# A change to a kernel

A Trainium2 kernel in raw Bass for eight cores. Each change is traced through the code before it is run; then its result is given, and at the end why.

## The inputs

From the reference program:

~~~python
kernel_name = 'mk_flamingo_gated_d1_seqx_r4_c58f4e'
~~~

The reference program's inputs, by name, type and shape, before any split over the cores:

~~~text
x: float32 [4, 1024, 256]
ctx_1024: float32 [4, 77, 256]
mask_BxS2_ff1: float32 [4, 77]
g_xattn: float32 [1]
g_ffn: float32 [1]
L0_xattn_wq: float32 [256, 256]
L0_xattn_wk: float32 [256, 256]
L0_xattn_wv: float32 [256, 256]
L0_xattn_ln_gamma: float32 [256]
L0_xattn_ln_beta: float32 [256]
L0_xattn_dense_w: float32 [256, 256]
L0_xattn_dense_b: float32 [256]
L0_ffn_wqkv: float32 [2, 256, 1536]
L0_ffn_q_scale: float32 [2, 64]
L0_ffn_k_scale: float32 [2, 64]
L0_ffn_wo: float32 [2, 512, 256]
L0_ffn_ln_g: float32 [2, 256]
L0_ffn_ln_b: float32 [2, 256]
L0_ffn_w1: float32 [2, 256, 1364]
L0_ffn_b1: float32 [2, 1364]
L0_ffn_w2: float32 [2, 682, 256]
L0_ffn_b2: float32 [2, 256]
~~~

## The kernel

This version passes the check below. Parts that the changes do not touch are left out, as marked.

~~~python
from contextlib import ExitStack
import numpy as np
import concourse.bass as bass
from concourse import mybir
from concourse.alu_op_type import AluOpType as ALU
ACT = mybir.ActivationFunctionType
AX = mybir.AxisListType
F32 = mybir.dt.float32
BF16 = mybir.dt.bfloat16
F32R = mybir.dt.float32r
P = 128
D = 256
DC = D // P
NB, S = 4, 1024
CTX = 77
LAYERS = 2
EPS5, EPS6 = 1e-5, 1e-6
XH, XD = 16, 16
XHC = P // XD
KVC = P + XHC
ROWS_OF_HEAD = S * XD // D
QT = S // P
H, HD = 8, 64
INNER = H * HD
HP = H // 2
HID = 682
MC = 114
NM = -(-HID // MC)
MW = [MC] * (NM - 1) + [HID - MC * (NM - 1)]
AW = DC * 3 * INNER + HP * D
MASKED = -1e30
NCORES = 8
T = 6
OWN = T - 1
FIRST_OUT = OWN * P
SECOND_AT = S - T * P
XHN = T * P // ROWS_OF_HEAD
# ... lines 38 to 44 left out
def position_tables(first_token):
    half = np.arange(0, HD, 2, dtype=np.float32)
    inv = (np.float32(1.0) / np.float32(10000.0) ** (half / np.float32(HD))).astype(np.float32)
# ... lines 48 to 50 left out
    base = ((half + np.float32(0.4 * HD)) / np.float32(1.4 * HD)).astype(np.float32)
    power = ((t - S // 2) / np.float32(64.0)).astype(np.float32)
    scale = (base[None, :] ** power[:, None]).astype(np.float32)
    scale = np.concatenate([scale, scale], -1)
    cos, sin = np.cos(freqs), np.sin(freqs)
    sign = np.concatenate([np.ones(HD // 2), -np.ones(HD // 2)]).astype(np.float32)
    t4 = np.stack([np.stack([cos * scale, sin * scale * sign], 1),
                   np.stack([cos / scale, sin / scale * sign], 1)], 1).astype(np.float32)
    return np.ascontiguousarray(t4.reshape(T, P, 2, 2, HD).transpose(1, 0, 2, 3, 4))
def masks(second):
    q, k = np.arange(P)[:, None], np.arange(P)[None, :]
    m = np.zeros((P, 2, 2, P), np.float32)
    m[:, :, 0] = np.where(k < q, MASKED, 0.0)[:, None]
    m[:, :, 1] = np.where(k > q, MASKED, 0.0)[:, None]
    if not second:
        m[:, 0, 0] = MASKED
# ... lines 67 to 74 left out
ROW_W = ROW["qk_scale"] + LAYERS * 2 * HD
COL = {"q_gamma": 0, "q_beta": DC, "mask": 2 * DC, "halo": 2 * DC + 1, "ln": 2 * DC + 2}
COL["b1"] = COL["ln"] + LAYERS * 2 * DC
COL_W = COL["b1"] + LAYERS * 2 * NM
def program(nc, ctx_in, x_seq, x_own, xw_in, dw, rows_in, cols_in, kv_rows_in, wqkv, wo, w1, w2,
            tables_in, masks_in, blocks_in, ident_in, out):
    ctx = ExitStack()
    with ctx:
        place = {"": -(-nc.sbuf_base // 64) * 64}
        def sb(name, shape, dt=F32, over=None, skip=0):
            words = int(np.prod(shape[1:])) * (2 if dt == BF16 else 4) // 4
            place[name] = place[over] + 4 * skip if over else place[""]
            if not over:
                place[""] += -(-words * 4 // 32) * 32
            return nc.alloc_sbuf_tensor_at(name, shape, dt, offset=place[name])
        def sem(name):
            return ctx.enter_context(nc.semaphore(name))
        def sems(names):
            return [sem(n) for n in names.split()]
# ... lines 94 to 100 stand in the diff
        attn_hi_sb = sb("attn_hi_sb", [P, AW], F32R)
        attn_lo_sb = sb("attn_lo_sb", [P, AW], F32R)
        attn_w = sb("attn_w", [P, AW], over="attn_lo_sb")
        w1_hi, w1_lo = (sb(n, [P, DC * 2 * HID], F32R) for n in ("w1_hi", "w1_lo"))
        w1_flat = sb("w1_flat", [P, DC * 2 * HID], over="w1_lo")
        w2_s = [sb(n, [MC, NM, D], F32R) for n in ("w2_hi", "w2_lo")]
        w2_in = sb("w2_in", [MC, NM, D], over="w2_lo")
        def attn_views(w):
            return (w[:, 0:DC * 3 * INNER].rearrange("p (c n) -> p c n", c=DC),
                    w[:, DC * 3 * INNER:AW].rearrange("p (c n) -> p c n", c=HP))
        def w1_view(w):
            return w[:, :].rearrange("p (c n) -> p c n", c=DC)
        wqkv_in, wo_in = attn_views(attn_w)
        wqkv_s, wo_s = zip(attn_views(attn_hi_sb), attn_views(attn_lo_sb))
        w1_in, w1_s = w1_view(w1_flat), (w1_view(w1_hi), w1_view(w1_lo))
        tab = sb("tab", [P, LAYERS, T, 2, 2, HD])
        mask_sb = sb("mask_sb", [P, 2, 2, P], BF16)
        XW = T * P + 2
        xT = sb("xT", [P, 2, DC, XW], F32R)
        probs = sb("probs", [P, 2, 4, 2 * P])
        pT = sb("pT", [P, 2, 4, 2, P])
        kH = sb("kH", [P, HP, T, P], F32R)
        spare = sb("spare", [P, HP * T * P])
        kL = sb("kL", [P, HP, T, P], F32R)
        values = sb("values", [P, T, INNER])
        sq = sb("sq", [P, 2, INNER])
        ssum = sb("ssum", [P, 2 * H])
        rn = sb("rn", [P, 2, 2 * H])
# ... lines 129 to 136 stand in the diff
        oraw = sb("oraw", [P, HP, P], over="spare", skip=INNER)
        onorm = sb("onorm", [P, HP, P])
        oT = sb("oT", [P, 2, HP, P], F32R)
        NMAX = GMAX * P
        shifted = sb("shifted", [P, T, P])
        fst = sb("fst", [P, GMAX, 2, 6])
        fmv = sb("fmv", [P, GMAX, 2])
        fve = sb("fve", [P, GMAX])
        frs = sb("frs", [P, GMAX])
        hn = sb("hn", [P, GMAX, D])
        hnT = sb("hnT", [P, DC, NMAX], over="rot")
        hnTh = sb("hnTh", [P, DC, NMAX], F32R, over="rot", skip=DC * NMAX)
        hnTl = sb("hnTl", [P, DC, NMAX], F32R, over="sq")
        hid = sb("hid", [P, NM, NMAX], over="values", skip=INNER)
        hidl = sb("hidl", [P, NM, NMAX], F32R, over="hid")
        hidh = sb("hidh", [P, NM, NMAX], F32R, over="probs")
        gel = sb("gel", [P, 2, NMAX], over="probs", skip=NM * NMAX)
        minus_half = sb("minus_half", [P, 8])
        ones = sb("ones", [P, P])
        ps = [ctx.enter_context(nc.psum_tensor(f"ps{i}", [P, 512], F32)) for i in range(8)]
# ... lines 157 to 168 left out
        xn = sb("xn", [P, XG, D], over="probs")
        xnT = sb("xnT", [P, 2, 2, DC, 2 * P], over="probs", skip=XG * D)
# ... lines 171 to 186 left out
        d_ctx, d_xw, d_rows, d_cols, d_own, d_dense, d_blocks, d_small, d_attn_w, d_output_w, d_tab, d_ffn_w, d_out = sems(
            "d_ctx d_xw d_rows d_cols d_own d_dense d_blocks d_small d_attn_w d_output_w d_tab d_ffn_w d_out")
        d_xq = sems("d_xq0 d_xq1")
        d_shifted = [sem(f"d_shifted{t}") for t in range(T)]
        consts_set, vp_ones, column_zeroed, tanh_done, folded, tab_ready = sems(
            "consts_set vp_ones column_zeroed tanh_done folded tab_ready")
        attn_hi, attn_lo, attn_lo_pool, w1_rounded, w1_split, w2_rounded, w2_split = sems(
            "attn_hi attn_lo attn_lo_pool w1_rounded w1_split w2_rounded w2_split")
        ctxT_ps, ctxT_ready, ctx_projected, ctx_stats, ctx_moments, ctx_var, ctx_rstd, ctx_normed, ctx_features = sems(
            "ctxT_ps ctxT_ready ctx_projected ctx_stats ctx_moments ctx_var ctx_rstd ctx_normed ctx_features")
        key_values_ps, key_values_ready = sems("key_values_ps key_values_ready")
        st_done, mv_done, ve_done, rs_done, std_inverted, normed = (
            {t: sem(f"{t}_{w}") for t in NORM_TILES}
            for w in ("stats", "moments", "var", "rstd", "std_inverted", "normed"))
        beta_added, xT_ps, xT_ready, queries_ps, xqT_ps, relu_ready, qprime_ready, attended = sems(
            "beta_added xT_ps xT_ready queries_ps xqT_ps relu_ready qprime_ready attended")
        z_sums_ready, z_ready, att_ready, attT_ps, attT_ready, dense_done, y_centred, x1_ready, x_ready = sems(
            "z_sums_ready z_ready att_ready attT_ps attT_ready dense_done y_centred x1_ready x_ready")
        halo_normed, ones_set, x1_gated = sems("halo_normed ones_set x1_gated")
        hT_ps, hT_ready, hTlo_ready, v_proj, k_proj, q_proj, v_ready = sems(
            "hT_ps hT_ready hTlo_ready v_proj k_proj q_proj v_ready")
        k_squared, k_summed, k_clipped, k_inverted = sems("k_squared k_summed k_clipped k_inverted")
# ... lines 209 to 216 stand in the diff
            "ffn_stats ffn_moments ffn_var ffn_rstd hn_ready hnT_ps hnT_ready hnT_hi hnT_lo0 hnT_lo1")
        expanded, gelu_ready, hid_ready, hid_hi, hid_lo, contracted, b2_added, summed_out = sems(
            "expanded gelu_ready hid_ready hid_hi hid_lo contracted b2_added summed_out")
        block = ctx.enter_context(nc.Block())
        HALF_SPLIT = ((0, 0), (0, 1), (1, 0))
        def f32(ap):
            return ap.bitcast(F32)
        def attn_parts():
            return [tuple(w[:, :, i * INNER:(i + 1) * INNER] for w in (wqkv_in, *wqkv_s)) for i in range(3)]\
                + [(wo_in, *wo_s)]
        def kv_before(l, t):
            return t if l == 0 else T + t - 1
        def q_before(l, t):
            return l * OWN + t - 1
        def first_tile(l):
            return 0 if l == 0 else 1
        def row(name, width, at=0, parts=P):
# ... lines 234 to 249 left out
            return ps[(2, 6)[k] + i]
        def xqT_bank(k, i):
            return ps[(0, 2)[k] + i]
        def y_bank(t):
            return ps[(0, 1, 2, 3, 7, 4)[t]][:, 0:D]
        def group_width(g):
            return len(GROUPS[g]) * P
        def hnT_bank(g, c):
            return ps[6][:, c * group_width(g):(c + 1) * group_width(g)] if g == 0 else ps[5 - c][:, 0:group_width(g)]
        def hidden_bank(g, m, part):
            if g == 0:
                return ps[(5, 4, 0, 1, 2, 3)[m]][:, part * group_width(g):(part + 1) * group_width(g)]
            return ps[2 * (m % 2) + part][:, 0:group_width(g)]
        def output_bank(t):
# ... lines 264 to 269 stand in the diff
            sp.dma_start(xq[:, 0:XG, :], x_view[:, 0:XG, :]).then_inc(d_xq[0], 16)
            sp.dma_start(ident[:, :], ident_in).then_inc(d_ctx, 16)
            sp.dma_start(ctx_sb[:, :], ctx_in).then_inc(d_ctx, 16)
            sp.dma_start(xw[:, :, :], xw_in).then_inc(d_xw, 16)
            sp.dma_start(xq[:, XG:QT, :], x_view[:, XG:QT, :]).then_inc(d_xq[1], 16)
            sp.dma_start(cols[:, :], cols_in).then_inc(d_cols, 16)
            sp.dma_start(kv_rows[:, :, :], kv_rows_in.partition_broadcast(CTX)).then_inc(d_rows, 16)
            sp.dma_start(rows[:, :], rows_in.partition_broadcast(P)).then_inc(d_rows, 16)
            sp.dma_start(blocks[:, :, :], blocks_in).then_inc(d_blocks, 16)
            sp.dma_start(dw_sb[:, :, :], dw.rearrange("(c p) n -> p c n", p=P)).then_inc(d_dense, 16)
            sp.dma_start(state[:, :, :], x_own.rearrange("(w p) d -> p w d", p=P)).then_inc(d_own, 16)
            def load_qkv_weights(l):
                sp.dma_start(wqkv_in, wqkv[l].rearrange("(c p) n -> p c n", p=P)).then_inc(d_attn_w, 16)
            def load_output_weights(l):
# ... lines 284 to 289 left out
            def load_shifted(l, t):
                half = slice(P, D)
# ... lines 292 to 299 left out
            sp.dma_start(tab[:, 0, :, :, :, :], tables_in).then_inc(d_tab, 16)
# ... lines 301 to 303 left out
                    load_shifted(l, t)
                    if t == T - 3 and l + 1 < LAYERS:
                        sp.wait_ge(q_proj, q_before(l, T - 1) + 1)
                        load_qkv_weights(l + 1)
                if l + 1 < LAYERS:
                    load_output_weights(l + 1)
                    sp.wait_ge(x_ready, T + OWN * (l + 1))
                    load_ffn_weights(l + 1)
            out_view = out.rearrange("(w p) d -> p w d", p=P)
            for t in range(1, T):
                sp.wait_ge(summed_out, t)
                sp.dma_start(out_view[:, t - 1, :], x1[:, t, :]).then_inc(d_out, 16)
            sp.wait_ge(d_out, 16 * OWN)
# ... lines 317 to 323 stand in the diff
            pool.wait_ge(consts_set, 1)
            def inverse_std(t, k, done):
                pool.wait_ge(ve_done[t], k + 1)
                pool.tensor_tensor(rs_of[t, k][:, :], ve_of[t, k][:, :], minus_half[:, 0:NORM_TILES[t][0]], ALU.pow)\
                    .then_inc(done, 1)
            def rstd_and_shift(t, k):
                inverse_std(t, k, std_inverted[t])
                pool.wait_ge(std_inverted[t], k + 1)
                pool.tensor_tensor(nm_of[t, k][:, :], nm_of[t, k][:, :], rs_of[t, k][:, :], ALU.mult)\
                    .then_inc(rs_done[t], 1)
            rstd_and_shift("lnx", 0)
            rstd_and_shift("lnx", 1)
            rstd_and_shift("lnq", 0)
# ... lines 337 to 341 left out
            for t in range(T):
                pool.tensor_tensor(state[:, t, :], state[:, t, :], bT[:, :], ALU.add).then_inc(beta_added, 1)
# ... lines 344 to 354 left out
            def invert_norms(t, n, half, clipped, inverted):
                c = slice(half * H, half * H + H)
                pool.wait_ge(clipped, n + 1)
                pool.tensor_tensor(rn[:, t % 2, c], ssum[:, c], minus_half[:, 0:H], ALU.pow).then_inc(inverted, 1)
            def invert_k(l, t):
                invert_norms(t, kv_before(l, t), 0, k_clipped, k_inverted)
            def invert_q(l, t):
                invert_norms(t, q_before(l, t), 1, q_clipped, q_inverted)
            def rotate_keys(l, t):
# ... lines 364 to 366 left out
                src = khat[:, :].rearrange("p (h d) -> p h d", h=H)
                pool.tensor_tensor(rot[:, 1, 0, :].rearrange("p (h d) -> p h d", h=H), src,
                                   tab[:, l, t:t + 1, 1, 0, :].to_broadcast((P, H, HD)), ALU.mult)
                dst = rot[:, 1, 1, :].rearrange("p (h a e) -> p h a e", h=H, a=2)
                src = khat[:, :].rearrange("p (h a e) -> p h a e", h=H, a=2)
                for a in range(2):
                    ins = pool.tensor_tensor(
                        dst[:, :, 1 - a, :], src[:, :, a, :],
                        tab[:, l, t:t + 1, 1, 1, a * 32:a * 32 + 32].to_broadcast((P, H, 32)), ALU.mult)
                ins.then_inc(k_prod, 1)
            def split_w1(l, piece, pieces):
                width = DC * 2 * HID // pieces
                part = slice(piece * width, (piece + 1) * width)
                pool.wait_ge(d_ffn_w, (l + 1) * 16 * 3)
                pool.tensor_tensor(w1_hi[:, part], w1_flat[:, part], ones[:, 0:1].to_broadcast((P, width)), ALU.mult)\
                    .then_inc(w1_rounded, 1)
                pool.wait_ge(w1_rounded, l * pieces + piece + 1)
                pool.tensor_tensor(w1_lo[:, part], w1_flat[:, part], f32(w1_hi[:, part]), ALU.subtract)\
                    .then_inc(w1_split, 1)
            def split_w2(l):
                parts = ((slice(0, MC), slice(0, NM - 1)), (slice(0, MW[-1]), slice(NM - 1, NM)))
                for r, m in parts:
                    width = (m.stop - m.start) * D
                    pool.tensor_tensor(w2_s[0][r, m, :].rearrange("p m n -> p (m n)"),
                                       w2_in[r, m, :].rearrange("p m n -> p (m n)"),
                                       ones[r, 0:1].to_broadcast((r.stop, width)), ALU.mult).then_inc(w2_rounded, 1)
# ... lines 393 to 404 left out
            def add_b2(l, g):
                for t in GROUPS[g]:
# ... lines 407 to 409 left out
                    pool.tensor_tensor(state[:, t, :], state[:, t, :], row("b2", D, l * D), ALU.add).then_inc(b2_added, 1)
# ... lines 411 to 450 left out
        def _(act):
            act.wait_ge(ctxT_ps, 1)
            act.activation(ctxT[:, :, 0:CTX], ps[5][:, 0:D].rearrange("p (c t) -> p c t", c=DC)[:, :, 0:CTX],
                           ACT.Copy).then_inc(ctxT_ready, 1)
            def normalise(t, k, src, dst):
                for j in range(NORM_TILES[t][0]):
                    act.wait_ge(rs_done[t], k + 1)
                    act.activation(dst(j), src(j), ACT.Identity, bias=nm_of[t, k][:, j:j + 1],
                                   scale=rs_of[t, k][:, j:j + 1]).then_inc(normed[t], 1)
            def x_in(k):
                normalise("lnx", k, lambda j: xq[:, XG * k + j, :], lambda j: xn[:, j, :])
                for i in range(2):
                    act.wait_ge(xT_ps, 2 * k + i + 1)
                    act.activation(xnT[:, k, i, :, :], xT_bank(k, i)[:, :].rearrange("p (c t) -> p c t", c=DC), ACT.Copy)\
# ... lines 465 to 467 left out
            def q_out(k):
                for i in range(2):
                    act.wait_ge(xqT_ps, 2 * k + i + 1)
                    act.wait_ge(d_cols, 16)
                    a0 = (2 * k + i) * 2 * P // XD
                    for c in range(DC):
                        act.activation(reluT[:, c, :, :, a0:a0 + 2 * P // XD],
                                       xqT_bank(k, i)[:, c * D:(c + 1) * D].rearrange("p (a i m) -> p m i a", i=2, m=QT),
                                       ACT.Relu, bias=col("q_beta", c), scale=col("q_gamma", c)).then_inc(relu_ready, 1)
            def round_attn(l):
                act.wait_ge(d_attn_w, (l + 1) * 16)
                for loaded, hi, _ in attn_parts()[0:3]:
                    act.activation(hi, loaded, ACT.Copy).then_inc(attn_hi, 1)
            def round_output(l):
                act.wait_ge(d_output_w, (l + 1) * 16)
                for loaded, hi, _ in attn_parts()[3:4]:
# ... lines 484 to 489 stand in the diff
                q_in(k)
                q_out(k)
            round_attn(0)
            round_output(0)
            for n in range(XHN // 4):
                act.wait_ge(attT_ps, n + 1)
                act.activation(attT[:, :, 4 * n:4 * n + 4, :],
                               ps[4 + n][:, :].rearrange("p (h i a) -> p i h a", h=4, i=2), ACT.Copy).then_inc(attT_ready, 1)
            def inner_input(k):
                for j in range(YG):
                    t = k * YG + j
                    act.wait_ge(rs_done["lnf"], k + 1)
                    ins = act.activation(state[:, t, :], x1[:, t, :], ACT.Identity, bias=nm_of["lnf", k][:, j:j + 1],
                                         scale=rs_of["lnf", k][:, j:j + 1])
                    if t == 0:
                        ins.then_inc(halo_normed, 1)
                        act.wait_ge(halo_normed, 1)
                        ins = act.activation(state[:, t, :], state[:, t, :], ACT.Copy, scale=col("halo"))
                    ins.then_inc(x_ready, 1)
            def copy_hT(l, t):
                act.wait_ge(hT_ps, kv_before(l, t) + 1)
                act.activation(xT[:, 0, :, 1 + t * P:1 + (t + 1) * P], ps[6][:, 0:D].rearrange("p (c t) -> p c t", c=DC),
                               ACT.Copy).then_inc(hT_ready, 1)
# ... lines 513 to 518 left out
                n = q_before(l, t)
                act.wait_ge(q_summed, n)
                act.wait_ge(q_prod, n + 1)
                act.activation(sq[:, 1, :], ps[4][:, :], ACT.Square).then_inc(q_squared, 1)
            def copy_v(l, t):
                act.wait_ge(v_proj, kv_before(l, t) + 1)
                act.activation(values[:, value_slot(l, t), :], v_bank(t)[:, :], ACT.Copy).then_inc(v_ready, 1)
            def round_q(l, t):
                act.wait_ge(qT_ps, q_before(l, t) + 1)
                act.activation(qS[:, 0, :, :], ps[4][:, :].rearrange("p (h t) -> p h t", h=HP), ACT.Copy).then_inc(q_hi, 1)
            def round_k(l, t):
                act.wait_ge(kT_ps, kv_before(l, t) + 1)
                act.activation(kH[:, :, t, :], kT_bank(t)[:, :].rearrange("p (h t) -> p h t", h=HP), ACT.Copy)\
# ... lines 532 to 544 stand in the diff
                act.wait_ge(pv_done, 2 * n)
                for i in range(2):
                    ins = act.activation(pT[:, a, 2 * i:2 * i + 2, :, :],
                                         ps[2 * a + i][:, :].rearrange("p (h b q) -> p h b q", h=2, b=2), ACT.Copy)
                ins.then_inc((pTA_ready, pTB_ready)[a], 1)
            def copy_o(l, t):
                n = q_before(l, t)
                act.wait_ge(pv_done, 2 * n + 2)
                act.wait_ge(on_ready, n)
                act.activation(oraw[:, :, :], ps[7][:, :].rearrange("p (h t) -> p h t", h=HP), ACT.Copy).then_inc(o_copied, 1)
            def step(l, t):
                if t > 1:
                    copy_o(l, t - 1)
                exps(l, t, 0)
# ... lines 559 to 569 left out
            def copy_hnT(l, g):
                act.wait_ge(expanded, (l * NG + g) * 2 * NM)
                for c in range(DC):
                    act.wait_ge(hnT_ps, (l * NG + g) * DC + (DC if g == 0 else c + 1))
                    act.activation(hnT[:, c, 0:group_width(g)], hnT_bank(g, c), ACT.Identity,
                                   bias=col("ln", l * 2 * DC + DC + c), scale=col("ln", l * 2 * DC + c)).then_inc(hnT_ready, 1)
            def gelu(l, g, m):
                act.wait_ge(expanded, (l * NG + g) * 2 * NM + 2 * m + (2 if g == 0 else 1))
                act.wait_ge(hid_ready, (l * NG + g) * NM + (m - 1 if m else 0))
                act.activation(gel[0:MW[m], m % 2, 0:group_width(g)], hidden_bank(g, m, 0)[0:MW[m]], ACT.Gelu,
                               bias=col("b1", l * 2 * NM + NM + m, parts=MW[m])).then_inc(gelu_ready, 1)
# ... lines 581 to 587 left out
            for l in range(LAYERS):
# ... lines 589 to 612 left out
                act.wait_ge(pv_done, 2 * q_before(l, T - 1) + 1)
# ... lines 614 to 630 left out
        def _(pe):
            pe.wait_ge(d_ctx, 32)
            for c in range(DC):
                mm = pe.transpose(ps[5][:, c * P:c * P + CTX], ctx_sb[:, c * P:(c + 1) * P], ident[0:CTX, 0:CTX])
# ... lines 635 to 647 left out
            def transposes_x(k):
                for i in range(2):
                    for jj in range(2):
                        pe.wait_ge(normed["lnx"], XG * k + 2 * i + jj + 1)
                        for c in range(DC):
                            mm = pe.transpose(xT_bank(k, i)[:, c * D + jj * P:c * D + (jj + 1) * P],
                                              xn[:, 2 * i + jj, c * P:(c + 1) * P], ident[:, :])
# ... lines 655 to 664 left out
            def transposes_q(k):
                for i in range(2):
                    for jj in range(2):
                        pe.wait_ge(normed["lnq"], XG * k + 2 * i + jj + 1)
                        for c in range(DC):
                            mm = pe.transpose(xqT_bank(k, i)[:, c * D + jj * P:c * D + (jj + 1) * P],
                                              qn[:, 2 * i + jj, c * P:(c + 1) * P], ident[:, :])
# ... lines 672 to 682 left out
            def transposes_att():
                pe.wait_ge(att_ready, QT)
                for h in range(XHN):
                    mm = pe.transpose(ps[4 + h // 4][:, h % 4 * P:(h % 4 + 1) * P],
                                      att[:, h, :, :].rearrange("p m e -> p (m e)"), ident[:, :])
                    if h % 4 == 3:
                        mm.then_inc(attT_ps, 1)
            def dense():
                heads = P // ROWS_OF_HEAD
                for t in range(T):
# ... lines 693 to 695 left out
                    for c in range(DC):
                        mm = pe.matmul(y_bank(t),
                                       attT[:, c, t * heads:(t + 1) * heads, :].rearrange("p h a -> p (h a)"),
                                       dw_sb[:, c, :], start=(c == 0), stop=False)
                    pe.wait_ge(ones_set, 1)
                    mm = pe.matmul(y_bank(t), ones[0:1, :], row("dense_b", D, parts=1), start=False, stop=True)
                    mm.then_inc(dense_done, 1)
            transposes_x(0)
            queries(0)
            transposes_x(1)
            project_context()
            queries(1)
            transposes_q(0)
            transposes_q(1)
            key_values()
            pe.wait_ge(key_values_ready, 1)
            attend(0)
# ... lines 713 to 719 stand in the diff
                    pe.wait_ge(after, count)
                for c in range(DC):
                    mm = pe.transpose(ps[6][:, c * P:(c + 1) * P], state[:, t, c * P:(c + 1) * P], ident[:, :])
                mm.then_inc(hT_ps, 1)
            def project(l, t, i, bank, done):
                pe.wait_ge(hTlo_ready, kv_before(l, t) + 1)
                for c in range(DC):
                    at = t * P + 1 - c
                    for n, (a, b) in enumerate(HALF_SPLIT):
                        mm = pe.matmul(bank[:, :], xT[:, a, c, at:at + P], wqkv_s[b][:, c, i * INNER:(i + 1) * INNER],
                                       start=(c == n == 0), stop=(c == DC - 1 and n == 2))
                mm.then_inc(done, 1)
            def project_q(l, t):
# ... lines 733 to 737 left out
            def transpose_rotated(l, i, bank, done):
                for hp in range(HP):
                    for a in range(2):
                        mm = pe.matmul(bank[:, hp * P:(hp + 1) * P], rot[:, i, a, hp * P:(hp + 1) * P],
                                       ident[:, :], start=(a == 0), stop=(a == 1), is_transpose=True)
                mm.then_inc(done, 1)
            def transpose_q(l, t):
                pe.wait_ge(q_prod, q_before(l, t) + 1)
                pe.wait_ge(q_squared, q_before(l, t) + 1)
                transpose_rotated(l, 0, ps[4], qT_ps)
            def transpose_k(l, t):
                pe.wait_ge(k_prod, kv_before(l, t) + 1)
                transpose_rotated(l, 1, kT_bank(t), kT_ps)
# ... lines 751 to 759 stand in the diff
                    pe.wait_ge(k_hi, kv_before(l, t) + 1)
                    pe.wait_ge(k_lo, kv_before(l, t) + 1)
                for j in range(2):
# ... lines 763 to 775 stand in the diff
                mm.then_inc(pT_ps, 1)
            def weigh(l, t, a):
                n = q_before(l, t)
                pe.wait_ge((pTA_ready, pTB_ready)[a], n + 1)
                pe.wait_ge(o_copied, n)
                if a == 0:
                    pe.wait_ge(v_ready, kv_before(l, t) + 1)
                for j in range(2):
                    hp = 2 * a + j
                    for b in range(2):
                        for half in range(2):
                            h = 2 * hp + half
                            mm = pe.matmul(ps[7][half * HD:(half + 1) * HD, hp * P:(hp + 1) * P],
                                           values[:, value_slot(l, t - 1 + b), h * HD:(h + 1) * HD],
                                           pT[:, a, 2 * half + j, b, :], start=(b == 0), stop=(b == 1))
                mm.then_inc(pv_done, 1)
            def spread_linv(l, t):
                pe.wait_ge(linv_wide_ready, q_before(l, t) + 1)
                for hp in range(HP):
                    mm = pe.transpose(linv_bank(t)[:, hp * P:(hp + 1) * P],
                                      linv_wide[:, hp * P:(hp + 1) * P], ident[:, :])
# ... lines 797 to 832 left out
            def transpose_hn(l, g):
                if g:
                    pe.wait_ge(hid_ready, (l * NG + g - 1) * NM + 2)
                for c in range(DC):
                    for j, t in enumerate(GROUPS[g]):
                        pe.wait_ge(hn_ready, q_before(l, t) + 1)
                        mm = pe.transpose(hnT_bank(g, c)[:, j * P:(j + 1) * P], hn[:, j, c * P:(c + 1) * P], ident[:, :])
                    mm.then_inc(hnT_ps, 1)
            def expand(l, g, m):
# ... lines 842 to 844 left out
                for part, off in ((0, HID), (1, 0)):
                    bank = hidden_bank(g, m, part)
                    for c in range(DC):
                        pe.wait_ge((hnT_lo0, hnT_lo1)[c], base + 1)
                        w = slice(off + m * MC, off + m * MC + MW[m])
# ... lines 850 to 935 left out
        def _(dve):
            dve.memset(ones[:, :], 1.0).then_inc(ones_set, 1)
            dve.memset(vp[:, :, P:KVC], 1.0).then_inc(vp_ones, 1)
            def stats(t, k, src, eps):
# ... lines 940 to 946 left out
                dve.tensor_scalar(nm_of[t, k][:, :], mv_of[t, k][:, :, 0], -1.0, None, ALU.mult)
                dve.tensor_scalar(ve_of[t, k][:, :], mv_of[t, k][:, :, 1], eps, None, ALU.add).then_inc(ve_done[t], 1)
# ... lines 949 to 954 left out
            def context_stats():
# ... lines 956 to 962 left out
                dve.tensor_scalar(cve[:, :], cmv[:, :, 1], EPS6, None, ALU.add).then_inc(ctx_var, 1)
            def context_features():
# ... lines 965 to 967 left out
                for i in range(2):
                    dve.tensor_scalar(kvh[:, i, :], ps[4][0:CTX, i * D:(i + 1) * D], cmv[:, i, 0:1], crs[:, i:i + 1],
                                      ALU.subtract, ALU.mult).then_inc(ctx_normed, 1)
                dve.wait_ge(ctx_normed, 2)
                dve.tensor_tensor(kvh[:, :, :], kvh[:, :, :], kv_rows[:, 0:1, :].to_broadcast((CTX, 2, D)), ALU.mult)\
                   .then_inc(ctx_normed, 1)
                dve.wait_ge(ctx_normed, 3)
                dve.tensor_tensor(kvh[:, :, :], kvh[:, :, :], kv_rows[:, 1:2, :].to_broadcast((CTX, 2, D)), ALU.add)\
                   .then_inc(ctx_normed, 1)
                dve.wait_ge(ctx_normed, 4)
                dve.tensor_scalar(kp[:, :], kvh[:, 0, :], 0.0, EPS6, ALU.max, ALU.add).then_inc(ctx_normed, 1)
                dve.wait_ge(ctx_normed, 5)
                em = col("mask", parts=CTX)
                dve.tensor_scalar(kp[:, :], kp[:, :], em, None, ALU.mult).then_inc(ctx_features, 1)
                dve.wait_ge(vp_ones, 1)
                dve.tensor_scalar(vp[:, :, 0:P], kvh[:, 1, :].rearrange("p (c e) -> p c e", c=DC), em, None, ALU.mult)\
                   .then_inc(ctx_features, 1)
            def mask_key_values():
                dve.wait_ge(key_values_ps, 1)
                dve.wait_ge(d_blocks, 16)
                dve.tensor_tensor(kvs[:, :, :], ps[5][:, 0:DC * KVC].rearrange("p (c n) -> p c n", c=DC),
                                  blocks[:, :, :], ALU.mult).then_inc(key_values_ready, 1)
            def add_eps(s):
                dve.wait_ge(relu_ready, 2 * 4)
                dve.tensor_scalar(qTs[:, :, XG * s:XG * s + XG, :],
                                  reluT[:, :, XG * s:XG * s + XG, :, :].rearrange("p c m i a -> p c m (i a)"),
                                  EPS6, None, ALU.add).then_inc(qprime_ready, 1)
            def divide(s):
                def heads(j):
                    return ps[4 + j][:, 0:DC * KVC].rearrange("p (c n) -> p c n", c=DC)
                own = [min(XHC, XHN - c * XHC) for c in range(DC)]
                for j in range(XG):
                    n = XG * s + j
                    dve.wait_ge(attended, n + 1)
                    for c in range(DC):
                        ins = dve.tensor_scalar(zinv[:, n, c * XHC:c * XHC + own[c]], heads(j)[:, c, P:P + own[c]], EPS6, None,
                                                ALU.add)
                    ins.then_inc(z_sums_ready, 1)
# ... lines 1006 to 1008 left out
                    for c in range(DC):
                        ins = dve.tensor_tensor(
                            att[:, c * XHC:c * XHC + own[c], n, :],
                            heads(j)[:, c, 0:own[c] * XD].rearrange("p (h e) -> p h e", h=own[c]),
                            zinv[:, n, c * XHC:c * XHC + own[c]].unsqueeze(2).to_broadcast((P, own[c], XD)), ALU.mult)
                    ins.then_inc(att_ready, 1)
# ... lines 1015 to 1017 left out
            def centre(k):
                for j in range(YG):
                    t = k * YG + j
                    dve.scalar_tensor_tensor(out=x1[:, t, :], in0=y_bank(t), scalar=mv_of["lno", k][:, j, 0:1], in1=gT[:, :],
                                             op0=ALU.subtract, op1=ALU.mult).then_inc(y_centred, 1)
            def residual(k):
                dve.wait_ge(beta_added, T)
                dve.wait_ge(rs_done["lno"], k + 1)
                dve.wait_ge(y_centred, (k + 1) * YG)
                for j in range(YG):
                    t = k * YG + j
                    dve.scalar_tensor_tensor(out=x1[:, t, :], in0=x1[:, t, :], scalar=rs_of["lno", k][:, j:j + 1],
                                             in1=state[:, t, :], op0=ALU.mult, op1=ALU.add).then_inc(x1_ready, 1)
                dve.wait_ge(x1_ready, (k + 1) * YG)
                stats("lnf", k, lambda j: x1[:, k * YG + j, :], EPS5)
            def scale_tables(l):
                dve.wait_ge(d_tab, 16)
# ... lines 1035 to 1042 stand in the diff
            q_stats(0)
            context_stats()
            dve.wait_ge(tanh_done, 1)
            dve.tensor_scalar(gT[:, :], row("gamma", D), tanh_g[:, 0:1], None, ALU.mult)
            dve.tensor_scalar(bT[:, :], row("beta", D), tanh_g[:, 0:1], None, ALU.mult).then_inc(folded, 1)
            q_stats(1)
            context_features()
            mask_key_values()
            add_eps(0)
            add_eps(1)
            divide(0)
            divide(1)
            scale_tables(1)
            scale_tables(0)
            def split_hT(l, t):
                n = kv_before(l, t)
                dve.wait_ge(hT_ready, n + 1)
                part = slice(1 + t * P, 1 + (t + 1) * P)
                dve.tensor_tensor(xT[:, 1, :, part], ps[6][:, 0:D].rearrange("p (c t) -> p c t", c=DC),
                                  f32(xT[:, 0, :, part]), ALU.subtract).then_inc(hTlo_ready, 1)
# ... lines 1063 to 1068 left out
            def sum_squares(l, n, half, squared, summed, clipped):
                c = slice(half * H, half * H + H)
                dve.wait_ge(squared, n + 1)
                dve.tensor_reduce(ssum[:, c], sq[:, half, :].rearrange("p (h d) -> p h d", h=H), AX.X, ALU.add)\
                   .then_inc(summed, 1)
                dve.wait_ge(summed, n + 1)
                dve.wait_ge((k_inverted, q_inverted)[half], n)
                dve.tensor_scalar(ssum[:, c], ssum[:, c], 1e-24, (1.0, 1.0 / 64.0)[half], ALU.max, ALU.mult)\
# ... lines 1077 to 1081 left out
            def rotate(l, t, i, src, done):
                dve.tensor_tensor(rot[:, i, 0, :].rearrange("p (h d) -> p h d", h=H), src.rearrange("p (h d) -> p h d", h=H),
                                  tab[:, l, t:t + 1, i, 0, :].to_broadcast((P, H, HD)), ALU.mult)
                dst = rot[:, i, 1, :].rearrange("p (h a e) -> p h a e", h=H, a=2)
                src = src.rearrange("p (h a e) -> p h a e", h=H, a=2)
                for a in range(2):
                    ins = dve.tensor_tensor(
                        dst[:, :, 1 - a, :], src[:, :, a, :],
                        tab[:, l, t:t + 1, i, 1, a * 32:a * 32 + 32].to_broadcast((P, H, 32)), ALU.mult)
                ins.then_inc(done, 1)
# ... lines 1092 to 1099 left out
            def normalise_keys(l, t):
                n = kv_before(l, t)
                dve.wait_ge(k_inverted, n + 1)
                dve.wait_ge(k_prod, n)
                dve.tensor_tensor(khat[:, :].rearrange("p (h d) -> p h d", h=H),
                                  k_bank(t)[:, :].rearrange("p (h d) -> p h d", h=H),
                                  rn[:, t % 2, 0:H].unsqueeze(2).to_broadcast((P, H, HD)), ALU.mult).then_inc(khat_ready, 1)
            def split_q(l, t):
                dve.wait_ge(q_hi, q_before(l, t) + 1)
                dve.tensor_tensor(qS[:, 1, :, :], ps[4][:, :].rearrange("p (h t) -> p h t", h=HP), f32(qS[:, 0, :, :]),
                                  ALU.subtract).then_inc(q_lo, 1)
            def split_k(l, t):
                dve.wait_ge(k_hi, kv_before(l, t) + 1)
                dve.tensor_tensor(kL[:, :, t, :], kT_bank(t)[:, :].rearrange("p (h t) -> p h t", h=HP), f32(kH[:, :, t, :]),
# ... lines 1114 to 1128 stand in the diff
            def invert_sums(l, t):
                n = q_before(l, t)
                dve.wait_ge(exped, 8 * n + 8)
                dve.reciprocal(linv[:, :], lsum[:, t % 2, :]).then_inc(linv_ready, 1)
                dve.wait_ge(linv_ready, n + 1)
                dve.wait_ge(linv_spread, n)
                dve.tensor_copy(linv_wide[:, :].rearrange("p (h d) -> p h d", h=H),
                                linv[:, :].unsqueeze(2).to_broadcast((P, H, HD))).then_inc(linv_wide_ready, 1)
            def normalise_o(l, t):
                n = q_before(l, t)
                dve.wait_ge(linv_spread, n + 1)
                dve.wait_ge(o_copied, n + 1)
                dve.tensor_tensor(onorm[:, :, :], oraw[:, :, :],
                                  linv_bank(t)[:, :].rearrange("p (h t) -> p h t", h=HP), ALU.mult).then_inc(on_ready, 1)
# ... lines 1143 to 1150 left out
            def group_var(l, g):
# ... lines 1152 to 1156 left out
                dve.tensor_scalar(fve[:, 0:n], fmv[:, 0:n, 1], EPS5, None, ALU.add).then_inc(ffn_var, 1)
            def group_apply(l, g):
# ... lines 1159 to 1161 left out
                for j, t in enumerate(GROUPS[g]):
                    dve.tensor_scalar(hn[:, j, 0:P], state[:, t, 0:P], fmv[:, j, 0:1], frs[:, j:j + 1],
                                      ALU.subtract, ALU.mult)
                    dve.tensor_scalar(hn[:, j, P:D], shifted[:, t, :], fmv[:, j, 0:1], frs[:, j:j + 1],
                                      ALU.subtract, ALU.mult).then_inc(hn_ready, 1)
# ... lines 1167 to 1197 left out
            def gate(l, g, m):
# ... lines 1199 to 1202 left out
                dve.scalar_tensor_tensor(out=hid[0:MW[m], m, 0:width], in0=hidden_bank(g, m, 1)[0:MW[m]],
                                         scalar=col("b1", l * 2 * NM + m, parts=MW[m]), in1=gel[0:MW[m], m % 2, 0:width],
                                         op0=ALU.add, op1=ALU.mult).then_inc(hid_ready, 1)
                dve.wait_ge(hid_ready, base * NM + m + 1)
                dve.tensor_copy(hidh[0:MW[m], m, 0:width], hid[0:MW[m], m, 0:width]).then_inc(hid_hi, 1)
            def add_output(l, t):
                n = q_before(l, t)
                if l + 1 < LAYERS:
                    dve.wait_ge(b2_added, n + 1)
                    dve.wait_ge(contracted, n + 1)
                    dve.tensor_tensor(state[:, t, :], output_bank(t), state[:, t, :], ALU.add).then_inc(x_ready, 1)
                else:
                    dve.wait_ge(x1_gated, t)
                    dve.wait_ge(contracted, n + 1)
                    dve.scalar_tensor_tensor(out=x1[:, t, :], in0=output_bank(t), scalar=tanh_g[:, 1:2],
                                             in1=x1[:, t, :], op0=ALU.mult, op1=ALU.add).then_inc(summed_out, 1)
            def gate_state(l, t):
                dve.wait_ge(b2_added, q_before(l, t) + 1)
                dve.scalar_tensor_tensor(out=x1[:, t, :], in0=state[:, t, :], scalar=tanh_g[:, 1:2], in1=x1[:, t, :],
                                         op0=ALU.mult, op1=ALU.add).then_inc(x1_gated, 1)
# ... lines 1223 to 1306 left out
def kernel(x, ctx_1024, mask_BxS2_ff1, g_xattn, g_ffn, L0_xattn_wq, L0_xattn_wk, L0_xattn_wv, L0_xattn_ln_gamma,
# ... lines 1308 to 1311 left out
    x, context, mask = np.asarray(x), np.asarray(ctx_1024), np.asarray(mask_BxS2_ff1)
# ... lines 1313 to 1323 left out
    shared = {"dw": np.asarray(L0_xattn_dense_w), "rows": rows, "wqkv": np.asarray(L0_ffn_wqkv), "wo": np.asarray(L0_ffn_wo),
              "w1": np.asarray(L0_ffn_w1), "w2": np.asarray(L0_ffn_w2), "blocks": block_diagonal(),
              "ident": np.eye(P, dtype=np.float32)}
    in_maps = []
    for core in range(NCORES):
        b, second = divmod(core, 2)
        first_head = SECOND_AT // ROWS_OF_HEAD if second else XH - P // ROWS_OF_HEAD
        heads = [(first_head + h) % XH for h in range(XH)]
        def by_head(a):
            parts = a.reshape(a.shape[:-1] + (XH, XD))
            return np.concatenate([parts[..., h, :] for h in heads], -1)
# ... lines 1335 to 1337 left out
        own = x[b, SECOND_AT:] if second else np.concatenate([np.zeros((P, D), np.float32), x[b, :OWN * P]])
        in_maps.append(shared | {
            "ctx": context[b], "x_seq": x[b], "x_own": own,
            "xw": xw.reshape(DC, P, 3 * D).transpose(1, 0, 2),
            "cols": np.concatenate([columns(gamma_h, P), columns(beta_h, P), columns(mask[b], CTX), halo, *ln_cols, *b1_cols], 1),
# ... lines 1343 to 1348 left out
    names = ("ctx", "x_seq", "x_own", "xw", "dw", "rows", "cols", "kv_rows", "wqkv", "wo", "w1", "w2",
             "tables", "masks", "blocks", "ident")
# ... lines 1351 to 1357 left out
~~~

## The check

Each version is built for the chip and then run in the instruction-level simulator with its race detector on. The run must end, and the outputs must be finite and agree with the reference within bounds. A version can fail by a data race, a semaphore race, a deadlock, NaN or inf, wrong values, a read of memory that it has not written, or a refusal by the build. The simulator fills memory that was never written with NaN and refuses most reads of bytes that still belong to an earlier tile.

## Change 1, to the kernel above

~~~diff
--- before.py
+++ after.py
@@ -94,7 +94,6 @@
         state = sb("state", [P, T, D])
         x1 = sb("x1", [P, T, D])
         ident = sb("ident", [P, P])
-        identb = sb("identb", [P, P], BF16)
         rows = sb("rows", [P, ROW_W])
         cols = sb("cols", [P, COL_W])
         tanh_g = sb("tanh_g", [P, 2])
@@ -129,8 +128,7 @@
         khat = sb("khat", [P, INNER])
         rot = sb("rot", [P, 2, 2, INNER])
         qS = sb("qS", [P, 2, HP, P], F32R)
-        negmax = sb("negmax", [P, 2, H])
-        rowmax = sb("rowmax", [P, 2, H])
+        minus_max = sb("minus_max", [P, 2, H])
         lsum = sb("lsum", [P, 2, H])
         linv = sb("linv", [P, H])
         linv_wide = sb("linv_wide", [P, INNER], over="spare")
@@ -209,8 +207,8 @@
         q_squared, q_summed, q_clipped, q_inverted = sems("q_squared q_summed q_clipped q_inverted")
         q_prod, khat_ready, k_prod, qT_ps, kT_ps, q_hi, q_lo, k_hi, k_lo = sems(
             "q_prod khat_ready k_prod qT_ps kT_ps q_hi q_lo k_hi k_lo")
-        scored, maxed, bias_ready, exped, pT_ps, pTA_ready, pTB_ready, pv_done = sems(
-            "scored maxed bias_ready exped pT_ps pTA_ready pTB_ready pv_done")
+        mask_ready, scored, maxed, exped, pT_ps, pTA_ready, pTB_ready, pv_done = sems(
+            "mask_ready scored maxed exped pT_ps pTA_ready pTB_ready pv_done")
         linv_ready, linv_wide_ready, linv_spread, o_copied, on_ready, oT_ready, oTlo_ready, wo_done, x_attn = sems(
             "linv_ready linv_wide_ready linv_spread o_copied on_ready oT_ready oTlo_ready wo_done x_attn")
         ffn_stats, ffn_moments, ffn_var, ffn_rstd, hn_ready, hnT_ps, hnT_ready, hnT_hi, hnT_lo0, hnT_lo1 = sems(
@@ -264,6 +262,10 @@
             return ps[{1: 7, 2: 6, 3: 7, 4: 0, 5: 1}[t]][:, 0:D]
         def value_slot(l, t):
             return t if l == 0 else max(t - 1, 0)
+        def head_of(a, i):
+            return 4 * a + 2 * (i % 2) + i // 2
+        def score_of(a, i):
+            return ps[2 * a + i // 2][:, i % 2 * D:(i % 2 + 1) * D]
         @block.sync
         def _(sp):
             x_view = x_seq.rearrange("(w p) d -> p w d", p=P)
@@ -317,7 +319,6 @@
         @block.gpsimd
         def _(pool):
             pool.dma_start(mask_sb[:, :, :, :], masks_in).then_inc(d_small, 16)
-            pool.dma_start(identb[:, :], ident_in).then_inc(d_small, 16)
             pool.memset(f32(xT[:, 0, 1, 0:1]), 0.0)
             pool.memset(f32(xT[:, 1, 1, 0:1]), 0.0).then_inc(column_zeroed, 1)
             pool.memset(minus_half[:, :], -0.5).then_inc(consts_set, 1)
@@ -484,6 +485,8 @@
                     act.activation(hi, loaded, ACT.Copy).then_inc(attn_hi, 1)
             x_in(0)
             x_in(1)
+            act.wait_ge(d_small, 16)
+            act.activation(mask_sb[:, :, :, :], mask_sb[:, :, :, :], ACT.Copy, scale=-1.0).then_inc(mask_ready, 1)
             act.wait_ge(d_rows, 32)
             act.activation(tanh_g[:, :], row("gates", 2), ACT.Tanh).then_inc(tanh_done, 1)
             for k in range(2):
@@ -532,13 +535,11 @@
                    .then_inc(k_hi, 1)
             def exps(l, t, a):
                 n = q_before(l, t)
-                act.wait_ge(pT_ps, 2 * n)
                 for i in range(4):
-                    h = 4 * a + 2 * (i % 2) + i // 2
-                    act.wait_ge(bias_ready, 4 * n + 2 * a + i // 2 + 1)
-                    act.activation(probs[:, a, i, :], ps[2 * a + i // 2][:, (i % 2) * D:(i % 2 + 1) * D], ACT.Exp,
-                                   scale=rn[:, t % 2, H + h:H + h + 1], bias=negmax[:, t % 2, h:h + 1],
-                                   accum_out=lsum[:, t % 2, h:h + 1]).then_inc(exped, 1)
+                    h = head_of(a, i)
+                    act.wait_ge(maxed, 8 * n + 4 * a + i + 1)
+                    act.activation(probs[:, a, i, :], probs[:, a, i, :], ACT.Exp, scale=-1.0,
+                                   bias=minus_max[:, t % 2, h:h + 1], accum_out=lsum[:, t % 2, h:h + 1]).then_inc(exped, 1)
             def copy_pT(l, t, a):
                 n = q_before(l, t)
                 act.wait_ge(pT_ps, 2 * n + a + 1)
@@ -713,7 +714,6 @@
             attend(1)
             transposes_att()
             dense()
-            pe.wait_ge(d_small, 32)
             def transpose_h(l, t, after, count):
                 pe.wait_ge(x_ready, inputs_ready(l, t))
                 if count:
@@ -751,9 +751,6 @@
             def score(l, t, a):
                 n = q_before(l, t)
                 pe.wait_ge((pTA_ready, pTB_ready)[a], n)
-                mask = mask_sb[:, min(t - 1, 1):min(t - 1, 1) + 1, :, :].rearrange("p x b k -> p x (b k)")
-                for i in range(2):
-                    pe.matmul(ps[2 * a + i][:, :], identb[:, :], mask.to_broadcast((P, 2, D)), start=True, stop=False)
                 if a == 0:
                     pe.wait_ge(q_hi, n + 1)
                     pe.wait_ge(q_lo, n + 1)
@@ -763,13 +760,15 @@
                     for part, (b, keys) in enumerate(((0, kH), (1, kH), (0, kL))):
                         for i in range(2):
                             own = slice(HD * i, HD * i + HD)
-                            mm = pe.matmul(ps[2 * a + i][:, j * D:(j + 1) * D], qS[own, b, 2 * a + j, :],
-                                           keys[own, 2 * a + j, t - 1:t + 1, :], start=False, stop=(j == 1 and part == 2))
+                            mm = pe.matmul(score_of(a, 2 * i + j), qS[own, b, 2 * a + j, :],
+                                           keys[own, 2 * a + j, t - 1:t + 1, :], start=(part == 0), stop=(part == 2))
                             if j == 1 and part == 2:
                                 mm.then_inc(scored, 1)
             def transpose_p(l, t, a):
+                n = q_before(l, t)
                 for i in range(4):
-                    pe.wait_ge(exped, 8 * q_before(l, t) + 4 * a + 2 * (i // 2) + 2)
+                    pe.wait_ge(maxed, 8 * n + 4 * a + 2 * (i // 2) + 2)
+                    pe.wait_ge(exped, 8 * n + 4 * a + i + 1)
                     for b in range(2):
                         c = (2 * (i % 2) + b) * P
                         mm = pe.transpose(ps[2 * a + i // 2][:, c:c + P], probs[:, a, i, b * P:(b + 1) * P], ident[:, :])
@@ -1035,8 +1034,9 @@
                 for i in range(2):
                     scale = row("qk_scale", HD, (l * 2 + i) * HD).unsqueeze(1)
                     for a in range(2):
-                        ins = dve.tensor_tensor(tab[:, l, :, i, a, :], tab[:, 0, :, i, a, :],
-                                                scale.to_broadcast((P, T, HD)), ALU.mult)
+                        ins = dve.scalar_tensor_tensor(out=tab[:, l, :, i, a, :], in0=tab[:, 0, :, i, a, :],
+                                                       scalar=(-1.0, 1.0)[i], in1=scale.to_broadcast((P, T, HD)),
+                                                       op0=ALU.mult, op1=ALU.mult)
                 ins.then_inc(tab_ready, 1)
             x_stats(0)
             x_stats(1)
@@ -1114,15 +1114,15 @@
                                   ALU.subtract).then_inc(k_lo, 1)
             def row_max(l, t, a):
                 n = q_before(l, t)
-                for i in range(2):
-                    heads = slice(4 * a + i, 4 * a + i + 3, 2)
-                    dve.wait_ge(scored, 4 * n + 2 * a + i + 1)
-                    dve.tensor_reduce(rowmax[:, t % 2, heads], ps[2 * a + i][:, :].rearrange("p (j k) -> p j k", j=2),
-                                      AX.X, ALU.max, negate=True).then_inc(maxed, 1)
-                    dve.wait_ge(maxed, 4 * n + 2 * a + i + 1)
-                    dve.wait_ge(q_inverted, n + 1)
-                    dve.tensor_tensor(negmax[:, t % 2, heads], rowmax[:, t % 2, heads],
-                                      rn[:, t % 2, H + heads.start:H + heads.stop:2], ALU.mult).then_inc(bias_ready, 1)
+                dve.wait_ge(q_inverted, n + 1)
+                dve.wait_ge(mask_ready, 1)
+                mask = mask_sb[:, min(t - 1, 1), :, :].rearrange("p b k -> p (b k)")
+                for i in range(4):
+                    h = head_of(a, i)
+                    dve.wait_ge(scored, 4 * n + 2 * a + i // 2 + 1)
+                    dve.tensor_tensor_reduce(out=probs[:, a, i, :], in0=score_of(a, i), in1=mask,
+                                             scale=rn[:, t % 2, H + h:H + h + 1], scalar=-MASKED, op0=ALU.add, op1=ALU.min,
+                                             accum_out=minus_max[:, t % 2, h:h + 1]).then_inc(maxed, 1)
             def add_to_state(l, t):
                 dve.wait_ge(wo_done, q_before(l, t) + 1)
                 dve.tensor_tensor(state[:, t, :], ps[6][:, 0:D], state[:, t, :], ALU.add).then_inc(x_attn, 1)
~~~

### Trace

1. The hunks in order:
 - `identb` goes from SBUF. `negmax` and `rowmax` become one `minus_max` [P,2,H].
 - `bias_ready` goes and `mask_ready` is added.
 - `head_of(a, i)` and `score_of(a, i)` are added as index helpers.
 - On Pool, the `identb` DMA goes, so `d_small` loses 16.
 - On ACT, `mask_sb` is multiplied by -1 in place after `d_small` 16.
 - `exps` reads and rewrites `probs` instead of reading PSUM. It waits on `maxed` and drops its waits on `pT_ps` and `bias_ready`.
 - On PE, the `d_small` 32 wait and the mask matmuls go. Score matmuls get their own `start`. `transpose_p` waits on `maxed` and `exped`.
 - `scale_tables` multiplies the query tables by -1.
 - `row_max` becomes four `tensor_tensor_reduce` per a, writing `probs` and `minus_max`.

2. Space and names. The bf16 `identb` saves 256 bytes per partition and one [P,2,H] buffer goes, so the total shrinks. The overlays name `spare`, `rot`, `sq`, `values`, `probs` and `attn_lo_sb`, none of which changes size. The printed uses of the removed names are removed with them.

3. Does the sign come out right? `scale_tables` uses `(-1.0, 1.0)[i]`. Queries use i=0 (`transpose_rotated(l, 0, ps[4], qT_ps)`) and keys use index 1 in `rotate_keys`. Both a=0 (cos) and a=1 (sin) of the query are negated, so the score is -s. The call order is `scale_tables(1)` then `scale_tables(0)`, so layer 1 still reads the unscaled `tab[:, 0]` and nothing is negated twice. Query norms are squared before the tables are applied. The new call has SBUF inputs, an immediate scalar and the same [P,T,HD] shapes, so the operands suit the Vector engine.

4. Mask values. The DMA gives 0 or about -1e30 in bf16; ACT makes it 0 or +1e30. `act.wait_ge(d_small, 16)` matches the one printed DMA left on that semaphore. The former total of 32 was mask plus `identb`, which agrees. The first DVE read follows `dve.wait_ge(mask_ready, 1)`, and there is no later writer. `ACT.Copy` with a `scale` is already printed for the halo, and the Trainium skill's ScalarE page gives func(scale*in+bias). `mask_sb[:, min(t - 1, 1), :, :]` flattens to [P,256], previous keys then current ones, matching `keys[own, 2 * a + j, t - 1:t + 1, :]`.

5. Does every score land where its reader looks? For half i and pair j, the target is `score_of(a, 2*i+j)`, bank 2a+i, columns j*256 onward: the old place. The head is 2(2a+j)+i = 4a+2j+i. `head_of(a, 2i+j)` gives 4a+2j+i. With a=1, i=1, j=0: index 2, bank 3, columns 0 to 255, head 5 both ways.

6. Can the second `start` in a bank damage the first group? The loop is j, part, i. Bank 2a+i receives parts 0,1,2 of j=0, then part 0 of j=1 with `start`. The Trainium skill's PSUM page says this clears the bits over the whole bank, not the data. The j=0 group has finished by then and receives no further matmul, so its columns survive. The two row halves write different banks, so two row tiles do not meet in one bank.

7. `scored` counts. Each a gives two increments, at j=1, part=2, for i=0 then 1. At n=0, a=0 the DVE waits 1,1,2,2; at a=1 it waits 3,3,4,4. At n=9 (last), a=1 waits end at 4*9+2+1+1=40, the total. When the count for a bank arrives, both of its column halves are complete, since matmuls complete in program order.

8. The new arithmetic. `op0=ALU.add` joins -s and the mask, `scale` applies rn, and `op1=ALU.min` starts from 1e30. So `probs` holds -s·rn and `minus_max` holds -max. `exps` computes exp(-probs + minus_max) = exp(s·rn - max). For the first core's tile 1, the previous block is wholly masked but each row's diagonal is open, so the minimum is a real score. Masked entries are about 1e30·rn; with a norm of order one that stays in fp32 and its exponential is 0. Overflow would need rn near 3e8, a query norm near 1e-8; tiles t≥1 are real tokens, so this closes. The operands are one PSUM tensor, one SBUF tensor and a [P,1] scalar, at partition 0. The skill allows one PSUM tensor input and does not count pointer scalars. It does not describe this instruction's `scale` operand, so acceptance of a pointer there is the remaining uncertainty.

9. Does the DVE overwrite `probs` while PE still transposes the previous tile? `exps` lost `pT_ps, 2 * n`, and `row_max` has no such wait. But `scored` for n comes after PE's `pe.wait_ge((pTA_ready, pTB_ready)[a], n)`. That increment comes from `copy_pT` of n-1, which waits `pT_ps, 2 * n + a + 1` with its own n, hence after the transposes of that a. At n=1, a=0: `pTA_ready` 1 needs `pT_ps` 1, the last read of `probs[:, 0]`. The `scored` wait closes it.

10. What of the overlays on `probs`? `xn` is read by PE in the prologue, before any score in PE program order. `hidh` between layers feeds the output contraction. The layer loop of PE is left out, but the former `exps` write also hung on `scored` through `bias_ready`, and the DVE now waits `scored` directly, so the new writer starts behind the same PE instruction.

11. `minus_max` and parity. Layer 0 t=5 and layer 1 t=1 share slot 1 with adjacent n=4 and 5. The write at n=5 follows `scored`, hence `pTA_ready` or `pTB_ready` 5, hence `copy_pT` of n=4, whose transposes waited `exped` of all four heads of that a. The old values were read by then.

12. `rn` and ACT. The read of `rn` moves from ACT to DVE, behind the kept `dve.wait_ge(q_inverted, n + 1)`. The next writer is Pool, which waits on `q_clipped`, produced on the DVE. The exact order of `row_max` against the clipping two tiles on is left out; a later clip on that queue is ordered after the read by the held FIFO, and the printed lines show no contrary order.

13. `maxed`, `exped` and PSUM reuse. `maxed` rises 8 per n. ACT waits 8n+4a+i+1, exactly its head; at n=9, a=1, i=3 that is 80, the total. Before PE transposes into bank 2a+i//2, it waits `maxed` 8n+4a+2(i//2)+2, so both DVE reads of that bank are over. At n=0, a=0: 2,2,4,4. Its `exped` wait is 8n+4a+i+1, so each head's row is finished. Any wait on `exped` elsewhere now implies the DVE read too. `invert_sums` still waits 8n+8.

14. Is there a cycle? For one a: score, then `row_max`, then `exps`, then transposes, then the copy, then the next score. The mask copy waits only on an early Pool DMA. No edge points backward.

15. Weighing. The riskiest access is the DVE write of `probs`, closed by `scored` behind `pTA_ready`/`pTB_ready`. Signs, indices and counts close. What remains is the pointer `scale` of the reduce (H) and, less, a semantic difference in it (F). The forecast is a pass.

Verdict before the run: it passes the check (chance of passing: 77 in 100).

### Result

The version passed the check. It also gave the right result on a Trainium2 chip.

## Why change 1 passed

A near version failed with a data race:

~~~text
PsumBankConflict: PSUM bank conflict (core 0): DVE READ(ps0) and the earlier PE WRITE(ps0) both use PSUM bank 0, partitions 0-31, and nothing orders them: the earlier instruction is PE instruction #177 and engine DVE is only synchronized with PE instructions through #171.
Prior Instruction I-1450 :  PE Matmult out=[dt.float32@ps0_set+256:[[512, 128], [1, 256]]] in=[dt.float32r@kL_71_set+768:[[3072, 64], [1, 256]], dt.float32r@qS_78_set+128:[[1024, 64], [1, 128]]] start_tensor_calc=False stop_tensor_calc=True tile_size=(64, 128) tile_position=(0, 0)  update:S[scored]++1
[cut]
~~~

From that version to this one (the hunks that bear on the fault; one other is left out):

~~~diff
--- before.py
+++ after.py
@@ -263,8 +263,8 @@
         def value_slot(l, t):
             return t if l == 0 else max(t - 1, 0)
-        def head_of(a, o):
-            return 4 * a + 2 * (o // 2) + o % 2
-        def score_of(a, o):
-            return ps[2 * a + o % 2][:, o // 2 * D:(o // 2 + 1) * D]
+        def head_of(a, i):
+            return 4 * a + 2 * (i % 2) + i // 2
+        def score_of(a, i):
+            return ps[2 * a + i // 2][:, i % 2 * D:(i % 2 + 1) * D]
         @block.sync
         def _(sp):
@@ -762,14 +761,16 @@
                         for i in range(2):
                             own = slice(HD * i, HD * i + HD)
-                            mm = pe.matmul(score_of(a, 2 * j + i), qS[own, b, 2 * a + j, :],
+                            mm = pe.matmul(score_of(a, 2 * i + j), qS[own, b, 2 * a + j, :],
                                            keys[own, 2 * a + j, t - 1:t + 1, :], start=(part == 0), stop=(part == 2))
-                            if part == 2:
+                            if j == 1 and part == 2:
                                 mm.then_inc(scored, 1)
             def transpose_p(l, t, a):
-                for o in range(4):
-                    pe.wait_ge(exped, 8 * q_before(l, t) + 4 * a + o + 1)
+                n = q_before(l, t)
+                for i in range(4):
+                    pe.wait_ge(maxed, 8 * n + 4 * a + 2 * (i // 2) + 2)
+                    pe.wait_ge(exped, 8 * n + 4 * a + i + 1)
                     for b in range(2):
-                        c = (o // 2 * 2 + b) * P
-                        mm = pe.transpose(ps[2 * a + o % 2][:, c:c + P], probs[:, a, o, b * P:(b + 1) * P], ident[:, :])
+                        c = (2 * (i % 2) + b) * P
+                        mm = pe.transpose(ps[2 * a + i // 2][:, c:c + P], probs[:, a, i, b * P:(b + 1) * P], ident[:, :])
                 mm.then_inc(pT_ps, 1)
             def weigh(l, t, a):
@@ -1117,8 +1118,8 @@
                 dve.wait_ge(mask_ready, 1)
                 mask = mask_sb[:, min(t - 1, 1), :, :].rearrange("p b k -> p (b k)")
-                for o in range(4):
-                    h = head_of(a, o)
-                    dve.wait_ge(scored, 8 * n + 4 * a + o + 1)
-                    dve.tensor_tensor_reduce(out=score_of(a, o), in0=score_of(a, o), in1=mask,
+                for i in range(4):
+                    h = head_of(a, i)
+                    dve.wait_ge(scored, 4 * n + 2 * a + i // 2 + 1)
+                    dve.tensor_tensor_reduce(out=probs[:, a, i, :], in0=score_of(a, i), in1=mask,
                                              scale=rn[:, t % 2, H + h:H + h + 1], scalar=-MASKED, op0=ALU.add, op1=ALU.min,
                                              accum_out=minus_max[:, t % 2, h:h + 1]).then_inc(maxed, 1)
~~~

The easiest place to break was the score bank. Each score bank holds two 256-column scores, and the DVE, which before took both in one `tensor_reduce`, now reads them one at a time with `in0=score_of(a, i)`. In this version `score_of` puts both pairs j of one half i in bank `2 * a + i // 2`, and `if j == 1 and part == 2:` raises `scored` only after the second of them. The wait `scored, 4 * n + 2 * a + i // 2 + 1` therefore means that PE has finished with that bank until the next transposes.

The near version also put half i in bank 2a+i, through `o % 2`, but raised `scored` at every `part == 2` and waited `8 * n + 4 * a + o + 1`. Its first wait for a bank was met after the j=0 group, while j=1 matmuls still wrote the bank's other half. The message names such a write: `ps0`, offset 256, 256 columns, a `kL` operand, `stop_tensor_calc=True`. That is the last j=1 matmul for i=0. PE instruction #177 lies beyond the DVE's synchronised #171. The rule, in the message and on the PSUM page, is that collision goes by bank and partition group, so disjoint columns do not help.

On the way back, `pe.wait_ge(maxed, 8 * n + 4 * a + 2 * (i // 2) + 2)` holds the transposes until both DVE reads of the bank are done.

The trace in hindsight. The forecast was right. Steps 7 and 13 decided it: `scored` waits of 1,1,2,2 and 3,3,4,4, ending at 40, and `maxed` ending at 80, close both directions of the bank.

Step 9 says "The `scored` wait closes it"; that holds, since `pTA_ready` of the previous n follows the transposes that read `probs`. Step 8's "rn near 3e8" is right for the masked product: 1e30 times 3e8 reaches about 3e38.

Step 3 has one order wrong: "Query norms are squared before the tables are applied" does not hold in time, since `act.wait_ge(q_prod, n + 1)` holds the Square until the table products are made. The norms escape the sign because the Square reads the projection in `ps[4]`, not `rot`. Step 2's list of overlaid names leaves out the printed `w1_lo`, `w2_lo` and `hid`, whose sizes do not change either. Step 12's "two tiles on" misses the layer boundary, where t=5 and t=1 share a slot of `rn` at adjacent n, as step 11 notes for `minus_max`. None of these touches the forecast. Step 10 leaned on the omitted PE layer loop, and step 12 on omitted lines for the order of `row_max` against a later clip. The result settles step 8's doubt: the build takes a pointer `scale` on the reduce, and the values agree, on the chip too.

To carry over. When a reader of PSUM moves to another engine and a bank holds several accumulation groups, check that the semaphore it waits on rises after the last write to the whole bank, and that the next writer waits for the last read of that bank.
